# A change to a kernel

A Trainium2 kernel in raw Bass. Each change is traced through the code before it is run; then its result is given, and at the end why.

## The inputs

From the reference program:

~~~python
kernel_name = 'mk_seq_postln_d1_jaxref_r4_756a73'
_drawn_inputs = setup_inputs
def setup_inputs(seed: int=0):
    np.random.seed(seed)
    _w = jnp.asarray
    def _L0_attn_setup():
        import jax, jax.numpy as jnp
        from jax import lax
        import numpy as np
        DIM = 256
        HEADS = 16
        B, N = (2, 512)
        def sn_dense(x, W, u, sigma_param):
            v = lax.stop_gradient(W @ u)
            v = lax.stop_gradient(v / jnp.linalg.norm(v, ord=2))
            u2 = lax.stop_gradient(W.T @ v)
            u2 = lax.stop_gradient(u2 / jnp.linalg.norm(u2, ord=2))
            sigma = jnp.einsum('c,cd,d->', v, W, u2)
            return x @ (sigma_param[0] / sigma * W)
        key = jax.random.key(seed)
        ks = jax.random.split(key, 5)
        std = 0.1
        batch = jax.random.normal(ks[0], (B, N, DIM), dtype=jnp.float32)
        W_qkv = jax.random.normal(ks[1], (DIM, 3 * DIM), dtype=jnp.float32) * std
        W_proj = jax.random.normal(ks[2], (DIM, DIM), dtype=jnp.float32) * std
        u_qkv = jax.random.normal(ks[3], (3 * DIM,), dtype=jnp.float32)
        u_qkv = u_qkv / jnp.linalg.norm(u_qkv)
        u_proj = jax.random.normal(ks[4], (DIM,), dtype=jnp.float32)
        u_proj = u_proj / jnp.linalg.norm(u_proj)
        sigma_qkv = jnp.ones((1,), dtype=jnp.float32)
        sigma_proj = jnp.ones((1,), dtype=jnp.float32)
        return {'batch': batch, 'W_qkv': W_qkv, 'u_qkv': u_qkv, 'sigma_qkv': sigma_qkv, 'W_proj': W_proj, 'u_proj': u_proj, 'sigma_proj': sigma_proj}
    _L0_attn_in = _L0_attn_setup()
    def _L0_ffn_setup():
        import jax, jax.numpy as jnp
        import numpy as np
        FP8_MAX = 448.0
        key = jax.random.key(seed)
        k_x, k_w, k_b = jax.random.split(key, 3)
        B, S, IN, OUT = (4, 2048, 256, 256)
        x = jax.random.normal(k_x, (B, S, IN), dtype=jnp.float32)
        w_fp32 = jax.random.normal(k_w, (OUT, IN), dtype=jnp.float32)
        weight_fp8 = w_fp32.astype(jnp.float8_e4m3fn).astype(jnp.float32)
        bias = jax.random.normal(k_b, (OUT,), dtype=jnp.float32)
        input_scale = jnp.ones((1,), dtype=jnp.float32)
        weight_scale = jnp.ones((1,), dtype=jnp.float32)
        return {'x': x, 'weight_fp8': weight_fp8, 'bias': bias, 'input_scale': input_scale, 'weight_scale': weight_scale}
    _L0_ffn_in = _L0_ffn_setup()
    _d = {'L0_attn_batch': _L0_attn_in['batch'], 'L0_attn_W_qkv': _L0_attn_in['W_qkv'], 'L0_attn_u_qkv': _L0_attn_in['u_qkv'], 'L0_attn_sigma_qkv': _L0_attn_in['sigma_qkv'], 'L0_attn_W_proj': _L0_attn_in['W_proj'], 'L0_attn_u_proj': _L0_attn_in['u_proj'], 'L0_attn_sigma_proj': _L0_attn_in['sigma_proj'], 'L0_ffn_weight_fp8': _L0_ffn_in['weight_fp8'], 'L0_ffn_bias': _L0_ffn_in['bias'], 'L0_ffn_input_scale': _L0_ffn_in['input_scale'], 'L0_ffn_weight_scale': _L0_ffn_in['weight_scale']}
    _x0 = _d['L0_attn_batch']
    _d['L0_attn_batch'] = jax.random.normal(jax.random.fold_in(jax.random.key(seed), 1), (16, 1024, 256), dtype=_x0.dtype)
    del _x0
    return _d
def setup_inputs(seed=0):
    import zlib
    import numpy as np
    out = dict(_drawn_inputs(seed))
    spreads = {}
    factors = {}
    for name, (base, spread) in spreads.items():
        noise = np.random.default_rng([zlib.crc32(name.encode()), seed]).standard_normal(out[name].shape)
        drawn = base * np.exp(spread * noise) if base else spread * noise
        out[name] = jnp.asarray(drawn.astype(out[name].dtype))
    for name, factor in factors.items():
        out[name] = (out[name] * factor).astype(out[name].dtype)
    return out
~~~

## The kernel

This version passes the check below. Parts that the changes do not touch are left out, as marked.

~~~python
import concourse.bass as bass
from concourse import mybir
from contextlib import ExitStack
FP32 = mybir.dt.float32
BF16 = mybir.dt.bfloat16
U32 = mybir.dt.uint32
ALU = mybir.AluOpType
ACT = mybir.ActivationFunctionType
AX = mybir.AxisListType
P = 128
NB, N, D = 16, 1024, 256
H, HD = 16, 16
HG = 4
NG = H // HG
GD = HG * HD
HALF = 512
NT = N // P
HT = HALF // P
KC = D // P
SCALE = float(HD) ** -0.5
# ... lines 21 to 27 left out
ROWS = len(Q_PARTS) * HD
STACK = ROWS + 3
class Memory:
    def __init__(self, nc, ctx):
        self.nc, self.ctx = nc, ctx
    def sb(self, name, shape, dt=FP32):
        return self.ctx.enter_context(self.nc.sbuf_tensor(name, shape, dt))
    def ps(self, name, shape, dt=FP32):
        return self.ctx.enter_context(self.nc.psum_tensor(name, shape, dt))
    def sem(self, name):
        return self.ctx.enter_context(self.nc.semaphore(name))
def wait_apart(eng, passed, sem, value):
    eng.wait_ge(sem, value)
    eng.sem_inc(passed, 1)
def wait_past(eng, sem, value):
    if not isinstance(value, int) or value > 0:
        eng.wait_ge(sem, value)
def weights_block(nc, mem, W, A):
    with ExitStack() as ctx:
# ... lines 47 to 68 left out
        t_qkv = m.ps("t_qkv", [P, 2, HALF])
        t_proj = m.ps("t_proj", [P, HALF])
        n_ps = m.ps("n_ps", [P, HALF])
        ffn_ps = m.ps("ffn_ps", [P, KC, D])
        loaded = m.sem("w_loaded")
# ... lines 74 to 84 left out
        with nc.Block() as block:
            @block.sync
            def _(sp):
                for c in range(KC):
                    rows = slice(c * P, (c + 1) * P)
                    sp.dma_start(qkv_raw[:, c, :], A["W_qkv"][rows, :]).then_inc(loaded, 16)
                    sp.dma_start(proj_raw[:, c, :], A["W_proj"][rows, :]).then_inc(loaded, 16)
                    sp.dma_start(ffn_raw[:, c, :], A["weight"][rows, :]).then_inc(loaded, 16)
                sp.dma_start(u_qkv[:], A["u_qkv"].partition_broadcast(P)).then_inc(loaded, 16)
                sp.dma_start(u_proj[:], A["u_proj"].partition_broadcast(P)).then_inc(loaded, 16)
                for i, name in enumerate(("sigma_qkv", "sigma_proj", "input_scale", "weight_scale")):
                    sp.dma_start(scal[:, i:i + 1], A[name].partition_broadcast(P)).then_inc(loaded, 16)
                sp.dma_start(bias_row[:], A["bias"].partition_broadcast(1)).then_inc(loaded, 16)
                sp.wait_ge(parts_ready, 1)
                sp.wait_ge(consts, 4)
                for i in range(3):
                    sp.dma_start(W["bias3"][i:i + 1, :], bias_parts[0:1, i, :]).then_inc(bias_placed, 16)
                sp.wait_ge(bias_placed, 48)
            @block.gpsimd
            def _(pool):
                pool.memset(W["ident"][:], 0.0).then_inc(const_step, 1)
# ... lines 106 to 109 left out
                for mat in (W["ident"], W["ident_b"]):
# ... lines 111 to 123 left out
            def _(pe):
                pe.wait_ge(consts, 1)
                pe.wait_ge(loaded, 16 * loads)
                for o in range(KC):
                    for c in range(KC):
                        last = nc.tensor.transpose(ffn_ps[:, c, o * P:(o + 1) * P],
                                                   ffn_raw[:, o, c * P:(c + 1) * P], W["ident"][:])
# ... lines 131 to 145 left out
            def _(dve):
# ... lines 147 to 152 left out
                dve.wait_ge(loaded, 16 * loads)
                for i, (raw, u, n) in enumerate(((qkv_raw, u_qkv, 3 * D), (proj_raw, u_proj, D))):
                    for c in range(KC):
                        step(nc.vector.tensor_tensor_reduce(
                            out=product[:, 0:n], in0=raw[:, c, :], in1=u[:], scale=1.0, scalar=0.0,
                            op0=ALU.mult, op1=ALU.add, accum_out=wu[:, i, c:c + 1]))
                for i in range(2):
                    for c in range(KC):
                        nc.vector.tensor_copy(wu_wide[:, i, c, :], wu[:, i, c:c + 1].to_broadcast([P, P]))
                nc.vector.tensor_tensor(wu_sq[:], wu[:], wu[:], ALU.mult).then_inc(wu_ready, 1)
                dve.wait_ge(ffn_t_ready, 1)
                step(nc.vector.tensor_scalar(ffn_t[:], ffn_ps[:], scal[:, 3:4], scal[:, 2:3], ALU.mult, ALU.mult))
# ... lines 165 to 173 left out
                nc.vector.reciprocal(W["inv_input_scale"][:], scal[:, 2:3])
# ... lines 175 to 179 left out
                step(nc.vector.tensor_tensor_reduce(
                    out=product[:, 0:3 * D], in0=wtwu[:, 0:3 * D], in1=wtwu[:, 0:3 * D], scale=1.0, scalar=0.0,
                    op0=ALU.mult, op1=ALU.add, accum_out=norms[:, 0:1]))
                step(nc.vector.tensor_tensor_reduce(
                    out=product[:, 0:D], in0=wtwu[:, 3 * D:4 * D], in1=wtwu[:, 3 * D:4 * D], scale=1.0, scalar=0.0,
                    op0=ALU.mult, op1=ALU.add, accum_out=norms[:, 1:2]))
                step(nc.vector.reciprocal(ratio[:], norms[:, 0:2]))
                nc.vector.tensor_tensor(ratio[:], ratio[:], norms[:, 2:4], ALU.mult).then_inc(ratio_ready, 1)
                dve.wait_ge(root_ready, 1)
                step(nc.vector.tensor_tensor(coef[:], coef[:], scal[:, 0:2], ALU.mult))
                for c in range(KC):
                    for part in range(2):
                        nc.vector.tensor_scalar(
                            W["qk"][:, c, :, part * GD:(part + 1) * GD],
                            qkv_raw[:, c, part * D:(part + 1) * D].rearrange("p (g d) -> p g d", g=NG),
                            coef[:, 0:1], None, ALU.mult)
                    nc.vector.tensor_scalar(W["v"][:, c, :], qkv_raw[:, c, 2 * D:3 * D], coef[:, 0:1], None, ALU.mult)
                    nc.vector.tensor_scalar(W["proj"][:, c, :], proj_raw[:, c, :], coef[:, 1:2], None, ALU.mult)
def project_block(nc, W, A, S, nb):
    with ExitStack() as ctx:
        m = Memory(nc, ctx)
        x_in = [m.sb(f"p_x{h}", [P, HT, D]) for h in range(2)]
        x_t = [m.sb(f"p_xt{h}", [P, KC, HALF]) for h in range(2)]
        parts = [m.sb(f"p_parts{h}", [P, 3, NG, HALF], BF16) for h in range(2)]
        left = [m.sb(f"p_left{i}", [P, HALF]) for i in range(2)]
        v_out = [m.sb(f"p_v{h}", [P, NG, HT, GD]) for h in range(2)]
        xt_ps = [m.ps(f"p_xtp{c}", [P, HALF]) for c in range(KC)]
        qk_ps = [m.ps(f"p_qkp{i}", [P, HALF]) for i in range(2)]
        v_ps = [m.ps(f"p_vp{i}", [P, HT // 2, D]) for i in range(2)]
# ... lines 209 to 221 left out
        with nc.Block() as block:
            @block.sync
            def _(sp):
                def load(b, h):
                    rows = A["x"][bass.ds(b * N + h * HALF, HALF), :]
                    sp.dma_start(x_in[h][:], rows.rearrange("(t p) d -> p t d", p=P)).then_inc(x_loaded[h], 16)
                def store(n, b, h):
                    cols = slice(h * HALF, (h + 1) * HALF)
                    sp.wait_ge(lo_ready, NG * (n + 1))
                    for part in range(3):
                        sp.dma_start(S["qk"][bass.ds(b, 1), :, part, :, cols].rearrange("a g r n -> r (a g) n"),
                                     parts[h][:, part]).then_inc(stored[h], 16)
                    sp.wait_ge(v_copied, 2 * n + 2)
                    sp.dma_start(
                        S["v"][bass.ds(b, 1), :, :, h * HT * GD:(h + 1) * HT * GD].rearrange("a g p n -> p (a g) n"),
                        v_out[h][:].rearrange("p g t d -> p g (t d)")).then_inc(stored[h], 16)
                for h in range(2):
                    sp.sem_inc(stored[h], 16)
                    load(0, h)
                with sp.Fori(0, nb - 1) as b:
                    for h in range(2):
                        sp.wait_ge(xt_ready, KC * (2 * b + h + 1))
                        load(b + 1, h)
                        store(2 * b + h, b, h)
                for h in range(2):
                    store(2 * nb - 2 + h, nb - 1, h)
                for h in range(2):
                    sp.wait_ge(stored[h], stores * nb + 16)
            @block.tensor
            def _(pe):
                def transpose_x(n, b, h):
                    pe.wait_ge(x_loaded[h], 16 * (b + 1))
                    for c in range(KC):
                        wait_past(pe, (xt_by_act, xt_by_dve)[c], n)
                        for t in range(HT):
                            last = nc.tensor.transpose(xt_ps[c][:, t * P:(t + 1) * P],
                                                       x_in[h][:, t, c * P:(c + 1) * P], W["ident"][:])
# ... lines 259 to 280 left out
                with pe.Fori(1, nb - 1) as b:
                    for h in range(2):
                        half(2 * b + h, b, h)
                half(2 * nb - 2, nb - 1, 0)
                half(2 * nb - 1, nb - 1, 1, last_half=True)
            def over_halves(eng, half):
                for h in range(2):
                    half(h, 0, h)
                with eng.Fori(1, nb) as b:
# ... lines 290 to 292 left out
            def _(act):
                def copy_xt(n, h):
                    act.wait_ge(xt_ready, KC * n + 1)
                    wait_past(act, v_copied, 2 * (n - 1))
                    nc.scalar.activation(x_t[h][:, 0, :], xt_ps[0][:], ACT.Copy).then_inc(xt_by_act, 1)
                def half(n, b, h):
                    copy_xt(n, h)
                    wait_past(act, stored[h], stores * b + 16)
                    for g in range(NG):
                        act.wait_ge(qk_ready, NG * n + g + 1)
                        nc.scalar.activation(parts[h][:, 0, g, :], qk_ps[g % 2][:], ACT.Copy).then_inc(hi_ready, 1)
                        act.wait_ge(left_ready, NG * n + g + 1)
                        nc.scalar.activation(parts[h][:, 1, g, :], left[g % 2][:], ACT.Copy).then_inc(mid_ready, 1)
                over_halves(act, half)
            @block.vector
            def _(dve):
                def half(n, b, h):
                    dve.wait_ge(xt_ready, KC * n + 2)
                    nc.vector.tensor_copy(x_t[h][:, 1, :], xt_ps[1][:]).then_inc(xt_by_dve, 1)
                    if not isinstance(n, int) or n > 0:
# ... lines 313 to 326 left out
                copy_v(2 * nb - 1, nb - 1, 1)
# ... lines 328 to 335 left out
                over_halves(pool, half)
STEPS = [(c, kt) for c in range(2) for kt in range(HT * (c + 1))]
NS = len(STEPS)
FIRST = {c: STEPS.index((c, 0)) for c in range(2)}
# ... lines 340 to 345 stand in the diff
    c, kt = STEPS[s]
    return kt >= HT * c
N_DIAG = sum(diagonal(s) for s in range(NS))
def diag_index(s):
    return sum(diagonal(i) for i in range(s))
def step_columns(s):
    c, kt = STEPS[s]
    first = max(c * HALF, kt * P)
    return first, (c + 1) * HALF - first
def maxima_jobs():
    out = []
    for qt in range(NT):
        keys = (qt + 1) * P
# ... lines 359 to 380 stand in the diff
            out.append(("split", e[1], 0, e[3]))
        if e[0] == "max" and e[2] == len(MAXIMA) - 1:
# ... lines 383 to 389 stand in the diff
    jobs_spent = steps_spent = 0
    out = [("begin", u, 0)]
    def lay_jobs():
        nonlocal jobs_spent
# ... lines 394 to 401 stand in the diff
                out.append((kind, u + du, x))
    for s in range(NS):
        if s == SPREAD_AT:
            out.append(("spread", u, 0))
        for pair in range(2):
            out.append(("scores", u, s, pair))
            steps_spent += step_columns(s)[1]
            lay_jobs()
        if s >= LAG or not first:
            behind = (s - LAG) % NS
# ... lines 412 to 417 stand in the diff
    return out
def attend_block(nc, W, S, nb):
    loops = nb - 1
    with ExitStack() as ctx:
        m = Memory(nc, ctx)
        q_stack = [m.sb(f"a_q{i}", [P, HG, N], BF16) for i in range(NG)]
        k_stack = [m.sb(f"a_k{i}", [P, HG, N], BF16) for i in range(NG)]
        v_in = [m.sb(f"a_vin{i}", [P, NT, GD]) for i in range(2)]
        v_ones = [m.sb(f"a_v{i}", [P, NT, HG, 2 * HD]) for i in range(2)]
        probs = [m.sb(f"a_probs{i}", [P, HG, HALF]) for i in range(PROBS)]
        neg_max = m.sb("a_neg_max", [P, NT, HG])
        neg_part = m.sb("a_neg_part", [P, 2, HT, HG])
        neg_left = m.sb("a_neg_left", [P, 2, HT, HG])
# ... lines 431 to 438 stand in the diff
        stack_loaded = [m.sem(f"a_stack_loaded{i}") for i in range(NG)]
        v_loaded = [m.sem(f"a_v_loaded{i}") for i in range(2)]
        scores_ready = m.sem("a_scores_ready")
        exp_done = m.sem("a_exp_done")
        causal_done = m.sem("a_causal_done")
        values_done = m.sem("a_values_done")
        evacuated = m.sem("a_evacuated")
        ring_full = m.sem("a_ring_full")
        ring_free = m.sem("a_ring_free")
        maxima_ready = m.sem("a_maxima_ready")
# ... lines 449 to 455 stand in the diff
        v_ones_ready = m.sem("a_v_ones_ready")
        stack_load = 16 * (len(Q_PARTS) + len(K_PARTS))
        shift_load = 16 * HG
        prologue = [("begin", -1, 0), ("spread", -1, 0)]
        prologue += [("max", 0, i) for i in range(MAXIMA_HALF + 3)] + [("shift", 0, 0)]
        prologue += [("max", 0, i) for i in range(MAXIMA_HALF + 3, len(MAXIMA))]
        prologue += group_events(0, first=True)
# ... lines 463 to 469 stand in the diff
        assert at_next - at_loop == NG * JOBS and NG * JOBS % RING == 0
        def run(eng, handle):
            for e in prologue:
                handle(e, 0)
            with eng.Fori(0, loops) as it:
                for e in body:
                    handle(e, it)
            for e in epilogue:
                handle(e, loops)
        with nc.Block() as block:
            @block.sync
            def _(sp):
                def load_group(u, it):
                    b, g, buf = it + u // NG, u % NG, u % NG
                    for r in range(len(Q_PARTS)):
                        rows = slice(r * HD, (r + 1) * HD)
                        for stack, part, first in ((k_stack, K_PARTS[r], GD), (q_stack, Q_PARTS[r], 0)):
                            src = S["qk"][bass.ds(b, 1), g, part, first:first + GD, :]
                            sp.dma_start(stack[buf][rows, :, :], src.rearrange("a (h d) n -> (a d) h n", h=HG)
                                         ).then_inc(stack_loaded[buf], 16)
                    if u >= 2 or not isinstance(it, int) or it > 0:
                        sp.wait_ge(v_spread, NG * it + u - 1)
                    src = S["v"][bass.ds(b, 1), g].rearrange("a p n -> (a p) n")
                    sp.dma_start(v_in[u % 2][:].rearrange("p t d -> p (t d)"), src).then_inc(v_loaded[u % 2], 16)
                def handle(e, it):
                    kind, u, x = e[:3]
                    if kind == "begin":
# ... lines 497 to 500 left out
                        elif not (isinstance(it, int) and it == loops and ahead >= NG):
                            if isinstance(it, int) and it == 0 and u < 1:
                                load_group(ahead, it)
                            else:
                                sp.wait_ge(scores_ready, 2 * NS * (NG * it + u - 1) + 1)
                                load_group(ahead, it)
                    if kind == "shift":
                        sp.wait_ge(ring_free, NG * JOBS * it + e[3] + 1)
# ... lines 509 to 522 stand in the diff
                    kind, u, x = e[:3]
                    group = NG * it + u
                    buf = u % NG
                    start_of_all = isinstance(it, int) and it == 0 and u == 0
                    if kind == "scores":
                        s, pair = x, e[3]
                        first, cols = step_columns(s)
                        c, kt = STEPS[s]
                        if isinstance(it, int) and it == 0 and s == 0 and pair == 0:
                            pe.wait_ge(k_ones_ready, NG)
                            pe.wait_ge(v_ones_ready, 1)
                        if kt == 0 and pair == 0:
                            pe.wait_ge(shift_loaded[c], shift_load * (group + 1))
                        if not (start_of_all and s == 0):
                            pe.wait_ge(exp_done, 2 * NS * group + 2 * s + pair - 1)
                        for i in range(2):
                            h = 2 * pair + i
                            last = nc.tensor.matmul(s_ps[pair][:, i, 0:cols],
                                                    k_stack[buf][0:STACK, h, kt * P:(kt + 1) * P],
                                                    q_stack[buf][0:STACK, h, first:first + cols],
                                                    start=True, stop=True)
                        last.then_inc(scores_ready, 1)
                    if kind == "values":
                        s = x
                        c, kt = STEPS[s]
                        first, cols = step_columns(s)
                        if s == 0:
                            pe.wait_ge(v_spread, group + 1)
                        if kt == 0 and not (start_of_all and c == 0):
                            pe.wait_ge(evacuated, 2 * group + c)
                        pe.wait_ge(exp_done, 2 * NS * group + 2 * s + 2)
                        if diagonal(s):
                            pe.wait_ge(causal_done, N_DIAG * group + diag_index(s) + 1)
                        at = first - c * HALF
                        for h in range(HG):
                            last = nc.tensor.matmul(pv_ps[32 * h:32 * h + 32, at:at + cols],
# ... lines 559 to 565 stand in the diff
                            pe.wait_ge(ring_free, number - RING + 1)
                    if kind == "max":
                        if x == 0:
                            pe.wait_ge(stack_loaded[buf], stack_load * (it + u // NG + 1))
                        qt, h0, heads, k0, n = MAXIMA[x]
                        for h in range(heads):
                            masked = k0 + n == (qt + 1) * P
                            last = nc.tensor.matmul(bank[:, h * n:(h + 1) * n],
                                                    q_stack[buf][0:ROWS, h0 + h, qt * P:(qt + 1) * P],
                                                    k_stack[buf][0:ROWS, h0 + h, k0:k0 + n],
                                                    start=True, stop=not masked)
                            if masked:
                                last = nc.tensor.matmul(bank[:, (h + 1) * n - P:(h + 1) * n], W["ident_b"][:],
                                                        W["causal"][:], start=False, stop=True)
                        last.then_inc(ring_full, 1)
                    if kind == "shift":
                        pe.wait_ge(split_step, 4 * (2 * group + x + 1))
                        for t in range(HT):
                            last = nc.tensor.transpose(bank[:].bitcast(BF16)[0:3 * HG, t * P:(t + 1) * P],
# ... lines 585 to 596 stand in the diff
                def handle(e, it):
                    kind, u, x = e[:3]
                    group = NG * it + u
                    start_of_all = isinstance(it, int) and it == 0 and u == 0
                    if kind == "scores":
                        s, pair = x, e[3]
                        _, cols = step_columns(s)
                        act.wait_ge(scores_ready, 2 * NS * group + 2 * s + pair + 1)
                        if pair == 0 and not (start_of_all and s < PROBS):
                            act.wait_ge(values_done, NS * group + s - PROBS + 1)
                        nc.scalar.activation(probs[s % PROBS][:, 2 * pair:2 * pair + 2, 0:cols],
                                             s_ps[pair][:, :, 0:cols], ACT.Exp, scale=SCALE).then_inc(exp_done, 1)
                    if kind == "evacuate":
# ... lines 610 to 616 stand in the diff
                                         W["ones_b"][ROWS:STACK, 0:1].unsqueeze(2).to_broadcast([3, HG, N]),
                                         ACT.Copy).then_inc(k_ones_ready, 1)
                run(act, handle)
            @block.vector
            def _(dve):
                def handle(e, it):
# ... lines 623 to 629 stand in the diff
                    if kind == "max":
                        qt, h0, heads, k0, n = MAXIMA[x]
                        if qt == 0 and not start_of_all:
                            dve.wait_ge(split_step, 4 * (2 * group - 1))
                        heads_of = slice(h0, h0 + heads)
                        to = neg_max[:, qt, heads_of] if qt < HT else neg_part[:, k0 // HALF, qt - HT, heads_of]
                        nc.vector.tensor_reduce(to, bank[:, 0:heads * n].rearrange("p (h k) -> p h k", h=heads),
                                                AX.X, ALU.max, negate=True).then_inc(ring_free, 1)
                        if x == len(MAXIMA) - 1:
                            if not start_of_all:
                                dve.wait_ge(split_step, 4 * 2 * group)
                            dve.wait_ge(ring_free, number + 1)
                            nc.vector.tensor_tensor(neg_max[:, HT:NT, :], neg_part[:, 0], neg_part[:, 1],
                                                    ALU.min).then_inc(maxima_ready, 1)
                    if kind == "shift":
                        if not start_of_all:
# ... lines 646 to 661 stand in the diff
            @block.gpsimd
            def _(pool):
                def handle(e, it):
                    kind, u, x = e[:3]
                    group = NG * it + u
                    start_of_all = isinstance(it, int) and it == 0 and u == 0
                    if kind == "spread" and not (isinstance(it, int) and it == loops and u == NG - 1):
                        if not (isinstance(it, int) and it == 0 and u < 1):
                            pool.wait_ge(values_done, NS * group)
                        wait_apart(pool, passed, v_loaded[(u + 1) % 2], 16 * (NG // 2 * it + (u + 1) // 2 + 1))
                        nc.gpsimd.tensor_copy(v_ones[(u + 1) % 2][:, :, :, 0:HD],
                                              v_in[(u + 1) % 2][:].rearrange("p t (h d) -> p t h d", h=HG)
                                              ).then_inc(v_spread, 1)
                    if kind == "scores" and e[3] == 1 and diagonal(x):
                        wait_apart(pool, passed, exp_done, 2 * NS * group + 2 * x + 2)
                        block_ = probs[x % PROBS][:, :, 0:P]
                        nc.gpsimd.affine_select(out=block_, in_=block_, compare_op=ALU.is_ge, fill=0.0, base=0,
                                                pattern=[[0, HG], [1, P]], channel_multiplier=-1
                                                ).then_inc(causal_done, 1)
                    if kind == "split":
                        steps = 4 * (2 * group + x)
                        if not start_of_all:
                            pool.wait_ge(shift_loaded[x], shift_load * group)
                        if x == 0:
                            wait_apart(pool, passed, ring_free, NG * JOBS * it + e[3] + 1)
                        else:
                            wait_apart(pool, passed, maxima_ready, group + 1)
                        tiles = slice(x * HT, (x + 1) * HT)
                        part = [shift[:, tiles, :, i] for i in range(3)]
                        nc.gpsimd.tensor_copy(part[0], neg_max[:, tiles]).then_inc(split_step, 1)
                        pool.wait_ge(split_step, steps + 1)
                        nc.gpsimd.tensor_tensor(neg_left[:, x], neg_max[:, tiles], part[0],
                                                ALU.subtract).then_inc(split_step, 1)
                        wait_apart(pool, passed, split_step, steps + 2)
# ... lines 696 to 710 stand in the diff
        x1 = [m.sb(f"f_x1{h}", [P, HT, D]) for h in two]
        scaled = [m.sb(f"f_scaled{h}", [P, HT, D]) for h in two]
        clipped = [m.sb(f"f_clipped{h}", [P, HT, D]) for h in two]
        power = m.sb("f_power", [P, HT, D])
        magic = [m.sb(f"f_magic{h}", [P, HT, D]) for h in two]
        shifted = m.sb("f_shifted", [P, HT, D])
        x_q = [m.sb(f"f_xq{h}", [P, HT, D], BF16) for h in two]
        x_qt = [m.sb(f"f_xqt{h}", [P, KC, HALF], BF16) for h in two]
        y2 = [m.sb(f"f_y2{h}", [P, HT, D]) for h in two]
        result = [m.sb(f"f_result{h}", [P, HT, D]) for h in two]
        stats = [m.sb(f"f_stats{i}", [P, HT, 6]) for i in two]
        mean_var = [m.sb(f"f_mv{i}", [P, HT, 2]) for i in two]
        var_eps = [m.sb(f"f_ve{i}", [P, HT]) for i in two]
# ... lines 724 to 737 stand in the diff
        mv_ready = [m.sem(f"f_mv_ready{i}") for i in two]
        eps_added = [m.sem(f"f_eps_added{i}") for i in two]
        rstd_ready = [m.sem(f"f_rstd_ready{i}") for i in two]
        x1_ready = m.sem("f_x1_ready")
        scaled_ready = m.sem("f_scaled_ready")
# ... lines 743 to 751 left out
        offset_ready = [m.sem(f"f_offset_ready{i}") for i in two]
        result_ready = m.sem("f_result_ready")
        stored = [m.sem(f"f_stored{h}") for h in two]
        def run(eng, parts):
            most = 3
            def turn(b, h):
                for ahead, function in parts:
                    n = 2 * b + h + ahead
                    if not isinstance(n, int) or 0 <= n < 2 * nb:
                        function(n, b + (h + ahead) // 2, (h + ahead) % 2)
            for i in range(-most, 2):
                turn(i // 2, i % 2)
            with eng.Fori(1, nb - 2) as b:
                for h in two:
                    turn(b, h)
            for i in range(2 * nb - 4, 2 * nb + 1):
                turn(i // 2, i % 2)
        with nc.Block() as block:
            @block.sync
            def _(sp):
                def load(n, b, h):
# ... lines 773 to 794 stand in the diff
                                                    W["proj"][:, c, :], start=c == 0, stop=c == KC - 1)
                    last.then_inc(proj_ready, 1)
                def transpose_rounded(n, b, h):
                    wait_past(pe, qt_copied, n)
# ... lines 799 to 804 left out
                def linear(n, b, h):
                    wait_past(pe, y2_ready, n)
                    pe.wait_ge(qt_copied, n + 1)
                    for t in range(HT):
                        nc.tensor.matmul(ffn_ps[:, t, :], W["ones_b"][:], W["bias3"][:], start=True, stop=False)
                        for c in range(KC):
                            for part in range(3):
                                last = nc.tensor.matmul(ffn_ps[:, t, :], x_qt[h][:, c, t * P:(t + 1) * P],
# ... lines 813 to 826 stand in the diff
                    for t in range(HT):
                        last = nc.scalar.activation(x1[h][:, t, :], y1[h][:, t, :], ACT.Identity,
                                                    scale=rstd[0][:, t:t + 1], bias=offset[0][:, t:t + 1])
                    last.then_inc(x1_ready, 1)
                def scale_input(n, b, h):
                    act.wait_ge(x1_ready, n + 1)
                    wait_past(act, clipped_ready, n - 1)
                    nc.scalar.activation(scaled[h][:], x1[h][:], ACT.Copy, scale=W["inv_input_scale"][:, 0:1]
                                         ).then_inc(scaled_ready, 1)
                def copy_rounded(n, b, h):
                    act.wait_ge(qt_ready, n + 1)
                    nc.scalar.activation(x_qt[h][:], q_ps[:], ACT.Copy).then_inc(qt_copied, 1)
                def second_normalise(n, b, h):
                    act.wait_ge(offset_ready[1], n + 1)
                    act.wait_ge(stored[h], 16 * b + 16)
                    for t in range(HT):
                        last = nc.scalar.activation(result[h][:, t, :], y2[h][:, t, :], ACT.Identity,
                                                    scale=rstd[1][:, t:t + 1], bias=offset[1][:, t:t + 1])
                    last.then_inc(result_ready, 1)
# ... lines 846 to 852 stand in the diff
            @block.vector
            def _(dve):
                def row_stats(y, i, n):
                    for t in range(HT):
# ... lines 857 to 870 left out
                def add_attention(n, b, h):
                    dve.wait_ge(proj_ready, n + 1)
                    wait_past(dve, x1_ready, n - 1)
                    nc.vector.tensor_tensor(y1[h][:], proj_ps[:], x_in[h][:], ALU.add).then_inc(y1_ready, 1)
                def find_magic(n, b, h):
# ... lines 876 to 883 left out
                    nc.vector.tensor_scalar(magic[h][:], power[:], ROUND_TO_4_BITS, FP8_MIN_NORMAL * ROUND_TO_4_BITS,
                                            ALU.mult, ALU.max).then_inc(magic_ready, 1)
# ... lines 886 to 889 left out
                for h in two:
                    dve.sem_inc(stored[h], 16)
                run(dve, [(-1, add_linear), (-1, second_stats), (2, add_attention), (1, find_magic),
                          (2, first_stats)])
            @block.gpsimd
            def _(pool):
                def norm(i, n, used):
# ... lines 897 to 900 left out
                    nc.gpsimd.tensor_tensor(neg_mean[i][:], mean_var[i][:, :, 0], W["minus_one"][:], ALU.mult
# ... lines 902 to 906 left out
                    nc.gpsimd.tensor_tensor(offset[i][:], neg_mean[i][:], rstd[i][:], ALU.mult
# ... lines 908 to 920 left out
                run(pool, [(1, first_norm), (0, take_magic), (-1, second_norm), (1, add_magic)])
def layer_program(nc, x, W_qkv, u_qkv, sigma_qkv, W_proj, u_proj, sigma_proj, weight, bias, input_scale,
                  weight_scale, result, nb=NB):
    A = {"x": x.rearrange("b n d -> (b n) d"), "W_qkv": W_qkv, "u_qkv": u_qkv, "sigma_qkv": sigma_qkv,
         "W_proj": W_proj, "u_proj": u_proj, "sigma_proj": sigma_proj, "weight": weight, "bias": bias,
         "input_scale": input_scale, "weight_scale": weight_scale,
         "result": result.rearrange("b n d -> (b n) d")}
# ... lines 928 to 934 stand in the diff
        W = {
            "qk": m.sb("w_qk", [P, KC, NG, P]),
            "v": m.sb("w_v", [P, KC, D]),
            "proj": m.sb("w_proj", [P, KC, D]),
# ... lines 939 to 941 left out
            "ident": m.sb("w_ident", [P, P]),
# ... lines 943 to 950 left out
        project_block(nc, W, A, S, nb)
        attend_block(nc, W, S, nb)
        finish_block(nc, W, A, S, nb)
# ... lines 954 to 956 left out
def kernel(**inputs):
# ... lines 958 to 962 left out
    for name in INPUTS:
        a = np.ascontiguousarray(inputs[name])
        arrays[name] = a
        args.append(nc.dram_tensor(name, a.shape, mybir.dt.from_np(a.dtype), kind="ExternalInput").ap())
    args.append(nc.dram_tensor("result", [NB, N, D], FP32, kind="ExternalOutput").ap())
# ... lines 968 to 970 left out
~~~

## The check

Each version is built for the chip and then run in the instruction-level simulator with its race detector on. The run must end, and the outputs must be finite and agree with the reference within bounds. A version can fail by a data race, a semaphore race, a deadlock, NaN or inf, wrong values, a read of memory that it has not written, or a refusal by the build. The simulator fills memory that was never written with NaN and refuses most reads of bytes that still belong to an earlier tile. The race detector takes semaphore waits and drains, with what follows from them, as order. Queue order serves between TensorE's matmuls and transposes, except in the row-tile case below; on another engine it does not order a compute instruction's write after an earlier compute instruction's read, whatever the distance. It also counts as data races, when nothing orders them, two engines on one PSUM bank and 32-partition quadrant, reads included; two matmuls from different row tiles of one tiling mode into one bank and quadrant; and two Pool instructions in which different Q7 cores both read or both write the same 16 partitions, the cores being counted from each operand's start partition. A wait on an engine's compute instruction covers its earlier compute instructions. Most reads of SBUF or PSUM bytes last written under another tensor's name are refused, padding included.

## Change 1, to the kernel above

~~~diff
--- before.py
+++ after.py
@@ -340,6 +340,7 @@
 LAST = {c: FIRST[c] + HT * (c + 1) - 1 for c in range(2)}
 PROBS = 4
 LAG = 2
+DIVIDE_AFTER = 2
 SPREAD_AT = 5
 RING = 3
 def diagonal(s):
@@ -359,22 +360,22 @@
         for k0 in range(0, keys, HALF):
             n = min(HALF, keys - k0)
             per = min(HG, HALF // n)
+            if k0 and per == 2:
+                per = 1
             out += [(qt, h, per, k0, n) for h in range(0, HG, per)]
     return out
 MAXIMA = maxima_jobs()
 MAXIMA_HALF = sum(qt < HT for qt, *_ in MAXIMA)
 def job_list():
     out = [("max", 1, i) for i in range(len(MAXIMA))]
-    out.insert(23, ("out", 0, 0))
     out.insert(MAXIMA_HALF + 3, ("shift", 1, 0))
-    out.insert(10, ("out", -1, 1))
     out.insert(3, ("shift", 0, 1))
     return out
 JOBS = len(job_list())
 def number_jobs(events, start):
     out = []
     for e in events:
-        if e[0] in ("max", "shift", "out"):
+        if e[0] in ("max", "shift"):
             e, start = e + (start,), start + 1
         out.append(e)
         if e[0] == "max" and e[2] == MAXIMA_HALF - 1:
@@ -383,7 +384,7 @@
             out.append(("split", e[1], 1, e[3]))
     return out, start
 def group_events(u, first=False, last=False):
-    cost = {"max": lambda i: MAXIMA[i][2] * MAXIMA[i][4] + 64, "out": lambda c: 700, "shift": lambda c: 350}
+    cost = {"max": lambda i: MAXIMA[i][2] * MAXIMA[i][4] + 64, "shift": lambda c: 350}
     todo = job_list()
     jobs_cost = sum(cost[kind](x) for kind, _, x in todo)
     steps_cost = sum(3 * step_columns(s)[1] for s in range(NS))
@@ -394,8 +395,6 @@
         while todo and jobs_spent * steps_cost <= steps_spent * jobs_cost:
             kind, du, x = todo[0]
             missing = (du < 0 and first) or (du > 0 and last)
-            if kind == "out" and not missing and ("evacuate", u + du, x) not in out:
-                break
             todo.pop(0)
             jobs_spent += cost[kind](x)
             if not missing:
@@ -412,6 +411,8 @@
             du = 0 if s >= LAG else -1
             out.append(("values", u + du, behind))
             out += [("evacuate", u + du, c) for c in range(2) if behind == LAST[c]]
+            out += [("divide", u + du, c) for c in range(2) if (behind - DIVIDE_AFTER) % NS == LAST[c]
+                    and (s >= LAG + DIVIDE_AFTER or not first)]
         steps_spent += step_columns(s)[1]
     steps_spent = steps_cost + 1
     lay_jobs()
@@ -431,8 +432,8 @@
         shift = m.sb("a_shift", [P, NT, HG, 3], BF16)
         shift_t = [m.sb(f"a_shift_t{c}", [HG * 3, HALF], BF16) for c in range(2)]
         out_t = [m.sb(f"a_out_t{c}", [P, HALF]) for c in range(2)]
-        inv_sum = [m.sb(f"a_inv{c}", [P, HT, HG]) for c in range(2)]
-        out_n = [m.sb(f"a_out_n{c}", [P, HT, HG, HD]) for c in range(2)]
+        sums = [m.sb(f"a_sums{c}", [P, HALF]) for c in range(2)]
+        out_n = [m.sb(f"a_out_n{c}", [P, HALF]) for c in range(2)]
         s_ps = [m.ps(f"a_s{i}", [P, 2, HALF]) for i in range(2)]
         pv_ps = m.ps("a_pv", [P, HALF])
         ring = [m.ps(f"a_ring{i}", [P, HALF]) for i in range(RING)]
@@ -449,7 +450,9 @@
         split_step = m.sem("a_split_step")
         shift_loaded = [m.sem(f"a_shift_loaded{c}") for c in range(2)]
         v_spread = m.sem("a_v_spread")
-        inv_ready = m.sem("a_inv_ready")
+        sums_moved = [m.sem(f"a_sums_moved{c}") for c in range(2)]
+        sums_ones = m.sem("a_sums_ones")
+        divided = m.sem("a_divided")
         out_stored = [m.sem(f"a_out_stored{c}") for c in range(2)]
         passed = m.sem("a_passed")
         k_ones_ready = m.sem("a_k_ones_ready")
@@ -463,7 +466,7 @@
         body = [e for u in range(1, NG + 1) for e in group_events(u)]
         epilogue = [e for u in range(1, NG) for e in group_events(u, last=u == NG - 1)]
         epilogue += [("values", NG - 1, s) for s in range(NS - LAG, NS)]
-        epilogue += [("evacuate", NG - 1, 1), ("out", NG - 1, 1)]
+        epilogue += [("evacuate", NG - 1, 1), ("divide", NG - 1, 1)]
         prologue, at_loop = number_jobs(prologue, 0)
         body, at_next = number_jobs(body, at_loop)
         epilogue, _ = number_jobs(epilogue, at_loop)
@@ -509,14 +512,26 @@
                         for h in range(HG):
                             sp.dma_start(q_stack[u % NG][ROWS:STACK, h, x * HALF:(x + 1) * HALF],
                                          shift_t[x][3 * h:3 * h + 3, :]).then_inc(shift_loaded[x], 16)
-                    if kind == "out":
-                        sp.wait_ge(ring_free, NG * JOBS * it + e[3] + 1)
+                    group = NG * it + u
+                    if kind == "evacuate":
+                        sp.wait_ge(evacuated, 2 * group + x + 1)
+                        if not (isinstance(it, int) and it == 0 and u == 0):
+                            sp.wait_ge(divided, 2 * group + x)
+                        elif x == 0:
+                            sp.wait_ge(sums_ones, 1)
+                        for h in range(HG):
+                            sp.dma_start(sums[x][32 * h:32 * h + HD, :],
+                                         out_t[x][32 * h + HD:32 * h + 2 * HD, :]).then_inc(sums_moved[x], 16)
+                    if kind == "divide":
+                        sp.wait_ge(divided, 2 * group + x + 2)
                         b, g = it + u // NG, u % NG
-                        dst = S["out"][bass.ds(b, 1), x, :, :, g * GD:(g + 1) * GD].rearrange("a p t n -> (a p) t n")
-                        sp.dma_start(dst, out_n[x][:].rearrange("p t h d -> p t (h d)")).then_inc(out_stored[x], 16)
+                        for h in range(HG):
+                            row = g * GD + h * HD
+                            dst = S["out"][bass.ds(b, 1), x, row:row + HD, :].rearrange("a d n -> (a d) n")
+                            sp.dma_start(dst, out_n[x][32 * h:32 * h + HD, :]).then_inc(out_stored[x], 16)
                 run(sp, handle)
                 for c in range(2):
-                    sp.wait_ge(out_stored[c], 16 * NG * nb + 16)
+                    sp.wait_ge(out_stored[c], 16 * HG * NG * nb + 16)
             @block.tensor
             def _(pe):
                 def handle(e, it):
@@ -559,7 +574,7 @@
                                                     v_ones[u % 2][:, kt, h, :], probs[s % PROBS][:, h, 0:cols],
                                                     start=kt == 0, stop=s == LAST[c])
                         last.then_inc(values_done, 1)
-                    if kind in ("max", "shift", "out"):
+                    if kind in ("max", "shift"):
                         number = NG * JOBS * it + e[3]
                         bank = ring[e[3] % RING]
                         if not (isinstance(number, int) and number < RING):
@@ -585,12 +600,6 @@
                                                        shift[:, x * HT + t, :, :].rearrange("p h k -> p (h k)"),
                                                        W["ident_b"][:])
                         last.then_inc(ring_full, 1)
-                    if kind == "out":
-                        pe.wait_ge(evacuated, 2 * group + x + 1)
-                        for t in range(HT):
-                            last = nc.tensor.transpose(bank[:, t * P:(t + 1) * P], out_t[x][:, t * P:(t + 1) * P],
-                                                       W["ident"][:])
-                        last.then_inc(ring_full, 1)
                 run(pe, handle)
             @block.scalar
             def _(act):
@@ -610,7 +619,7 @@
                         c = x
                         act.wait_ge(values_done, NS * group + LAST[c] + 1)
                         if not start_of_all:
-                            act.wait_ge(inv_ready, 2 * group + c)
+                            act.wait_ge(divided, 2 * group + c)
                         nc.scalar.activation(out_t[c][:], pv_ps[:], ACT.Copy).then_inc(evacuated, 1)
                 for i in range(NG):
                     nc.scalar.activation(k_stack[i][ROWS:STACK, :, :],
@@ -623,7 +632,7 @@
                     kind, u, x = e[:3]
                     group = NG * it + u
                     start_of_all = isinstance(it, int) and it == 0 and u == 0
-                    if kind in ("max", "shift", "out"):
+                    if kind in ("max", "shift"):
                         number = NG * JOBS * it + e[3]
                         bank = ring[e[3] % RING]
                         dve.wait_ge(ring_full, number + 1)
@@ -646,16 +655,7 @@
                             dve.wait_ge(shift_loaded[x], shift_load * group)
                         nc.vector.tensor_copy(shift_t[x][:], bank[:].bitcast(BF16)[0:3 * HG, 0:HALF]
                                               ).then_inc(ring_free, 1)
-                    if kind == "out":
-                        view = bank[:].rearrange("p (t h d) -> p t h d", t=HT, h=HG)
-                        nc.vector.reciprocal(inv_sum[x][:], view[:, :, :, HD]).then_inc(inv_ready, 1)
-                        if not start_of_all:
-                            dve.wait_ge(out_stored[x], 16 * group + 16)
-                        dve.wait_ge(inv_ready, 2 * group + x + 2)
-                        nc.vector.tensor_tensor(out_n[x][:], view[:, :, :, 0:HD],
-                                                inv_sum[x][:].unsqueeze(3).to_broadcast([P, HT, HG, HD]),
-                                                ALU.mult).then_inc(ring_free, 1)
-                dve.sem_inc(inv_ready, 1)
+                dve.sem_inc(divided, 1)
                 for c in range(2):
                     dve.sem_inc(out_stored[c], 16)
                 run(dve, handle)
@@ -696,15 +696,22 @@
                         nc.gpsimd.tensor_copy(part[1], neg_left[:, x]).then_inc(split_step, 1)
                         pool.wait_ge(split_step, steps + 3)
                         nc.gpsimd.tensor_tensor(part[2], neg_left[:, x], part[1], ALU.subtract).then_inc(split_step, 1)
+                    if kind == "divide":
+                        if not start_of_all:
+                            pool.wait_ge(out_stored[x], 16 * HG * group + 16)
+                        pool.wait_ge(sums_moved[x], 16 * HG * (group + 1))
+                        nc.gpsimd.tensor_tensor(out_n[x][:], out_t[x][:], sums[x][:], ALU.divide).then_inc(divided, 1)
                 for i in range(2):
                     last = nc.gpsimd.memset(v_ones[i][:, :, :, HD:2 * HD], 1.0)
                 last.then_inc(v_ones_ready, 1)
+                for c in range(2):
+                    last = nc.gpsimd.memset(sums[c][:], 1.0)
+                last.then_inc(sums_ones, 1)
                 run(pool, handle)
 def finish_block(nc, W, A, S, nb):
     with ExitStack() as ctx:
         m = Memory(nc, ctx)
         two = range(2)
-        o_in = [m.sb(f"f_o{h}", [P, HT, D]) for h in two]
         x_in = [m.sb(f"f_x{h}", [P, HT, D]) for h in two]
         o_t = [m.sb(f"f_ot{h}", [P, KC, HALF]) for h in two]
         y1 = [m.sb(f"f_y1{h}", [P, HT, D]) for h in two]
@@ -724,14 +731,11 @@
         rstd = [m.sb(f"f_rstd{i}", [P, HT]) for i in two]
         neg_mean = [m.sb(f"f_neg_mean{i}", [P, HT]) for i in two]
         offset = [m.sb(f"f_offset{i}", [P, HT]) for i in two]
-        o_ps = [m.ps(f"f_ops{c}", [P, HALF]) for c in range(KC)]
         proj_ps = m.ps("f_projps", [P, HT, D])
         q_ps = m.ps("f_qps", [P, KC, HALF], BF16)
         ffn_ps = m.ps("f_ffnps", [P, HT, D])
         passed = m.sem("f_passed")
         loaded = [m.sem(f"f_loaded{h}") for h in two]
-        ot_ready = m.sem("f_ot_ready")
-        ot_copied = m.sem("f_ot_copied")
         proj_ready = m.sem("f_proj_ready")
         y1_ready = m.sem("f_y1_ready")
         stats_ready = [m.sem(f"f_stats_ready{i}") for i in two]
@@ -773,22 +777,14 @@
                     wait_past(sp, y1_ready, n - 1)
                     src = A["x"][bass.ds(b * N + h * HALF, HALF), :]
                     sp.dma_start(x_in[h][:], src.rearrange("(t p) d -> p t d", p=P)).then_inc(loaded[h], 16)
-                    src = S["out"][bass.ds(b, 1), h].rearrange("a p t d -> (a p) t d")
-                    sp.dma_start(o_in[h][:], src).then_inc(loaded[h], 16)
+                    src = S["out"][bass.ds(b, 1), h].rearrange("a (c p) n -> (a p) c n", p=P)
+                    sp.dma_start(o_t[h][:], src).then_inc(loaded[h], 16)
                 run(sp, [(3, load)])
             @block.tensor
             def _(pe):
-                def transpose_output(n, b, h):
-                    pe.wait_ge(loaded[h], 32 * (b + 1))
-                    wait_past(pe, ot_copied, KC * n)
-                    for c in range(KC):
-                        for t in range(HT):
-                            last = nc.tensor.transpose(o_ps[c][:, t * P:(t + 1) * P],
-                                                       o_in[h][:, t, c * P:(c + 1) * P], W["ident"][:])
-                        last.then_inc(ot_ready, 1)
                 def project(n, b, h):
                     wait_past(pe, y1_ready, n)
-                    pe.wait_ge(ot_copied, KC * (n + 1))
+                    pe.wait_ge(loaded[h], 32 * (b + 1))
                     for t in range(HT):
                         for c in range(KC):
                             last = nc.tensor.matmul(proj_ps[:, t, :], o_t[h][:, c, t * P:(t + 1) * P],
@@ -813,14 +809,9 @@
                                                         W["ffn"][:, part, c, :], start=False,
                                                         stop=(c, part) == (KC - 1, 2))
                     last.then_inc(ffn_ready, 1)
-                run(pe, [(2, project), (0, transpose_rounded), (3, transpose_output), (0, linear)])
+                run(pe, [(2, project), (0, transpose_rounded), (0, linear)])
             @block.scalar
             def _(act):
-                def copy_output(n, b, h):
-                    wait_past(act, proj_ready, n - 1)
-                    for c in range(KC):
-                        act.wait_ge(ot_ready, KC * n + c + 1)
-                        nc.scalar.activation(o_t[h][:, c, :], o_ps[c][:], ACT.Copy).then_inc(ot_copied, 1)
                 def first_normalise(n, b, h):
                     act.wait_ge(offset_ready[0], n + 1)
                     wait_past(act, y2_ready, n - 1)
@@ -846,7 +837,7 @@
                     act.wait_ge(result_ready, n + 1)
                     dst = A["result"][bass.ds(b * N + h * HALF, HALF), :]
                     act.dma_start(dst.rearrange("(t p) d -> p t d", p=P), result[h][:]).then_inc(stored[h], 16)
-                run(act, [(1, first_normalise), (1, scale_input), (0, copy_rounded), (3, copy_output),
+                run(act, [(1, first_normalise), (1, scale_input), (0, copy_rounded),
                           (-1, second_normalise)])
                 for h in two:
                     act.wait_ge(stored[h], 16 * nb + 16)
@@ -928,7 +919,7 @@
     S = {
         "qk": nc.dram_tensor("scratch_qk", [nb, NG, 3, P, N], BF16, kind="Internal").ap(),
         "v": nc.dram_tensor("scratch_v", [nb, NG, P, NT * GD], FP32, kind="Internal").ap(),
-        "out": nc.dram_tensor("scratch_out", [nb, 2, P, HT, D], FP32, kind="Internal").ap(),
+        "out": nc.dram_tensor("scratch_out", [nb, 2, D, HALF], FP32, kind="Internal").ap(),
     }
     with ExitStack() as ctx:
         m = Memory(nc, ctx)
~~~

### Trace

1. The hunks in order:
 - `DIVIDE_AFTER = 2` is a new constant used by `group_events`.
 - `maxima_jobs` splits heads singly where `k0 and per == 2`. `job_list` and `number_jobs` lose "out".
 - `group_events` loses the "out" cost and its break, and gains "divide" events.
 - Buffers: `inv_sum` goes, `sums` [P, 512] x2 arrives, `out_n` becomes [P, 512] x2.
 - Semaphores: `inv_ready` goes; `sums_moved[2]`, `sums_ones` and `divided` arrive. The epilogue ends with `("divide", NG - 1, 1)`.
 - SP: "evacuate" issues 4 DMAs from `out_t` to `sums`; "divide" issues 4 DMAs from `out_n` to `S["out"]`. The final wait is `16 * HG * NG * nb + 16`.
 - PE loses the output transpose. ACT waits on `divided` in "evacuate". DVE loses reciprocal and multiply, and seeds `divided` with 1.
 - Pool gains the divide and the memset of `sums`.
 - `finish_block` loads `o_t` directly; `o_in`, `o_ps`, `ot_ready` and `ot_copied` go. `scratch_out` becomes [nb, 2, D, HALF].

2. Job count. `MAXIMA` for qt 0 to 3 gives 1 + 2 + 4 + 4 = 11, so `MAXIMA_HALF` is 11. qt 4 gives 4 + 1 = 5. qt 5 gives 4 + 4 = 8, since n = 256 now goes head by head. qt 6 and qt 7 give 8 each. The total is 40. With two shifts, `JOBS` = 42, the same as the old 38 + 4. `NG * JOBS` = 168, and 168 % 3 = 0. The prologue holds 40 + 1 jobs plus 42 in group 0, so `at_loop` = 83. The body is 4 x 42 = 168, so the assert holds. Ring slots stay aligned across trips.

3. Does the per-head split reach the right columns of `neg_part`? For qt 5 and k0 = 512, `heads_of` is `slice(h0, h0 + 1)` and h0 runs 0 to 3, so all four heads are written. The masked block is at columns n - P to n of the bank, which is right with h = 0. This closes.

4. Operands and space. The divide on Pool reads `out_t[x]` and `sums[x]` and writes `out_n[x]`, all SBUF, so the PSUM ban is not touched. PSUM in the attend block is 4 + 1 + 3 = 8 banks, unchanged. SBUF grows by about 6 KiB per partition. The large printed items (stacks 64 KiB, probs 32 KiB, `v_ones` 8 KiB, `v_in` 4 KiB) leave wide room under the 208 KiB that the Trainium skill's "SBUF — State Buffer" gives as usable. Whether Pool takes `ALU.divide` at the build is not stated by the Trainium skill; nothing printed speaks against it.

5. First writers of `sums`. Pool memsets both tiles to 1.0, and the last memset increments `sums_ones`. SP waits for it at evacuate (0, 0) and stays behind that wait for later events. The DMA overwrites rows 32h to 32h + 15, and rows 32h + 16 to 32h + 31 keep 1.0. Thus the full-tile divide reads no unwritten bytes. `out_t` is written on all 128 partitions from `pv_ps`, whose four matmuls write 32 rows each.

6. Placement of "divide". The steps are 4 for c = 0 and 8 for c = 1, so NS = 12, `LAST[0]` = 3, `LAST[1]` = 11. The code has `behind = (s - LAG) % NS` and `du = 0 if s >= LAG else -1`.
 - Evacuate c = 0: behind = 3, s = 5, du = 0, owner u.
 - Evacuate c = 1: behind = 11, s = 1, du = -1, owner u - 1.
 - Divide c = 0: `(behind - 2) % 12 == 3` gives behind = 5, s = 7, du = 0, owner u.
 - Divide c = 1: `(behind - 2) % 12 == 11` gives behind = 1, s = 3. Here s >= 2, so du = 0 and the owner is u.

7. Is owner u right for divide c = 1? The chunk evacuated two value steps earlier, at s = 1, was that of u - 1. The guard `(s >= LAG + DIVIDE_AFTER or not first)` drops the event at s = 3 in the first group, which fits an owner of u - 1. But the tuple is `("divide", u + du, c)` with du = 0. In group u the event is labelled (u, 1), while chunk (u, 1) is evacuated only at s = 1 of group u + 1. The label is a full group early.

8. Running it. The prologue emits evacuate (0, 0), then divide (0, 0). Pool skips `out_stored` at the start, waits `sums_moved[0]` >= 64, divides, and `divided` goes from 1 to 2. SP waits `divided` >= 0 + 0 + 2 and stores. Divide (0, 1) is absent from the prologue.
 First loop trip, it = 0, u = 1:
 - s = 1: evacuate (0, 1). ACT waits `divided` >= 1, which is met. SP waits `evacuated` >= 2 and `divided` >= 1, then moves the sums, so `sums_moved[1]` reaches 64.
 - s = 3: divide (1, 1), group = 1. Pool runs `pool.wait_ge(out_stored[x], 16 * HG * group + 16)`, that is `out_stored[1]` >= 80.

9. Who can raise `out_stored[1]` to 80? DVE seeds it with 16. The only other increments are SP's four stores under a "divide" event with x = 1. The first such event is this same (1, 1), and SP first waits `divided` >= 2 * 1 + 1 + 2 = 5. `divided` stands at 2, and only Pool's divide raises it. Pool waits for SP's stores, and SP waits for Pool's divide.

10. Would other waits free it? Even past the first wait, Pool needs `sums_moved[1]` >= 64 * 2 = 128. The second set of moves comes from evacuate (1, 1), after this divide in SP's own order. Divide (1, 0) at s = 7 lies behind the blocked event on both queues. Nothing can deliver (0, 1).

11. Does another fault come earlier? ACT's rewrite of `out_t[0]` at evacuate (1, 0) waits for `divided` >= 2, which covers Pool's read, and Pool had waited for the `sums` DMA that read `out_t[0]`. The `sums[0]` rewrite by SP waits on the same count. Each store and move wait uses full totals of four DMAs, 64 per group, so no partial DMA count satisfies one. No race shows before the stall.

12. The remaining places. Output rows `g * GD + h * HD` with 16 rows each cover 256 = D, and `(c p) n -> p c n` in the load matches the old `o_t` layout. `loaded[h]` still gets two DMAs, 32 per trip. `o_t` reuse by load n waits on `y1_ready` n - 1, which follows the project that read the same half two turns earlier. These close, though the finish block is never reached.

13. Weighing. The `u + du` label on divide c = 1 blocks Pool on `out_stored[1]` >= 80 and SP on `divided` >= 5 in the first trip, on every schedule. The small rival is a build refusal of the divide on Pool. The forecast is a deadlock early in the attend block.

Verdict before the run: it deadlocks (chance of passing: 3 in 100).

### Result

The version was refused by the build.

~~~text
AssertionError: tensor_tensor on nc.gpsimd: divide with in0 dt.float32, in1 dt.float32 and out dt.float32 has no Pool-engine datapath: with a floating-point out the Pool engine runs only pow, or add, subtract and mult on floating-point inputs (neuron-cc: NCC_IBIR766 "the Pool engine only supports pow/add/subtract/mult for float TensorTensor", or NCC_IXCG966 / NCC_IXCG083 when in0 is a 32- or 64-bit integer); use nc.vector.tensor_tensor
  line 662, in attend_block: @block.gpsimd
  line 710, in _: run(pool, handle)
  line 476, in run: handle(e, 0)
  line 703, in handle: nc.gpsimd.tensor_tensor(out_n[x][:], out_t[x][:], sums[x][:], ALU.divide).then_inc(divided, 1)
~~~

## Trying a fix

The message refuses ALU.divide in a Pool tensor_tensor with float32 inputs and output: that engine runs only pow, add, subtract and mult there. Line 703 is the new divide into out_n, first built from the prologue, which holds divide (0, 0). This repair puts the quotient on another engine. The Vector engine is named by the message, did the removed normalising and already seeds divided and out_stored, so the counts stay as they are. The refusal hides the fault of steps 7 to 9: at s = 3 the value step 1 belongs to u, but the step two earlier, 11, belongs to u - 1, so the label must be u - 1. Its owner test has to use LAG + DIVIDE_AFTER, as the guard for the first group already does.

~~~diff
--- before.py
+++ after.py
@@ -412,5 +412,6 @@
             out.append(("values", u + du, behind))
             out += [("evacuate", u + du, c) for c in range(2) if behind == LAST[c]]
-            out += [("divide", u + du, c) for c in range(2) if (behind - DIVIDE_AFTER) % NS == LAST[c]
+            divide_du = 0 if s >= LAG + DIVIDE_AFTER else -1
+            out += [("divide", u + divide_du, c) for c in range(2) if (behind - DIVIDE_AFTER) % NS == LAST[c]
                     and (s >= LAG + DIVIDE_AFTER or not first)]
         steps_spent += step_columns(s)[1]
@@ -656,4 +657,9 @@
                         nc.vector.tensor_copy(shift_t[x][:], bank[:].bitcast(BF16)[0:3 * HG, 0:HALF]
                                               ).then_inc(ring_free, 1)
+                    if kind == "divide":
+                        if not start_of_all:
+                            dve.wait_ge(out_stored[x], 16 * HG * group + 16)
+                        dve.wait_ge(sums_moved[x], 16 * HG * (group + 1))
+                        nc.vector.tensor_tensor(out_n[x][:], out_t[x][:], sums[x][:], ALU.divide).then_inc(divided, 1)
                 dve.sem_inc(divided, 1)
                 for c in range(2):
@@ -697,9 +703,4 @@
                         pool.wait_ge(split_step, steps + 3)
                         nc.gpsimd.tensor_tensor(part[2], neg_left[:, x], part[1], ALU.subtract).then_inc(split_step, 1)
-                    if kind == "divide":
-                        if not start_of_all:
-                            pool.wait_ge(out_stored[x], 16 * HG * group + 16)
-                        pool.wait_ge(sums_moved[x], 16 * HG * (group + 1))
-                        nc.gpsimd.tensor_tensor(out_n[x][:], out_t[x][:], sums[x][:], ALU.divide).then_inc(divided, 1)
                 for i in range(2):
                     last = nc.gpsimd.memset(v_ones[i][:, :, :, HD:2 * HD], 1.0)
~~~

The Vector engine takes the division, and divide (0, 1) now follows evacuate (0, 1), waiting for out_stored[1] >= 16 and sums_moved[1] >= 64, both reachable. The divided count then rises in chunk order, 2, 3, 4, as its waiters expect. The new risk is a cycle through the Vector queue, but every divide wait rests on earlier events. No buffer or PSUM bank is added. A fault in left-out lines remains possible, with small weight. Chance of passing: 87 in 100.

The patched version was refused by the build.

~~~text
DOES NOT COMPILE: (TensorTensor: I-5546)Source Kernel "kernel:"File "kernel.py",line 663 [INTERNAL_ERROR] [NCC_IXCG966] Instruction engine check failed (DVE)
 6# 0x000055F90F8EF59B in bin/walrus_driver
[cut]
~~~

### A second try, on top of the first

The run shows that the first try's cause was right about Pool, but its patch fell short: it trusted the Vector engine with the same operation. The message names a TensorTensor and a failed DVE engine check at line 663, inside attend_block; its tail is cut. Its one new Vector tensor_tensor is the ALU.divide that the patch put there, and every other printed one uses mult, add, subtract or min, so the divide operation itself is refused. The repair needs operations that the passing kernel already built: its "out" job took nc.vector.reciprocal, waited for inv_ready and multiplied. Here the reciprocal can be taken in place in sums, since its constant rows stay 1.0 and the others are moved in afresh. A dependent Vector read needs a wait, so inv_ready returns without its seed, with target 2 * group + x + 1.

~~~diff
--- before.py
+++ after.py
@@ -455,4 +455,5 @@
         sums_ones = m.sem("a_sums_ones")
         divided = m.sem("a_divided")
+        inv_ready = m.sem("a_inv_ready")
         out_stored = [m.sem(f"a_out_stored{c}") for c in range(2)]
         passed = m.sem("a_passed")
@@ -658,8 +659,10 @@
                                               ).then_inc(ring_free, 1)
                     if kind == "divide":
+                        dve.wait_ge(sums_moved[x], 16 * HG * (group + 1))
+                        nc.vector.reciprocal(sums[x][:], sums[x][:]).then_inc(inv_ready, 1)
                         if not start_of_all:
                             dve.wait_ge(out_stored[x], 16 * HG * group + 16)
-                        dve.wait_ge(sums_moved[x], 16 * HG * (group + 1))
-                        nc.vector.tensor_tensor(out_n[x][:], out_t[x][:], sums[x][:], ALU.divide).then_inc(divided, 1)
+                        dve.wait_ge(inv_ready, 2 * group + x + 1)
+                        nc.vector.tensor_tensor(out_n[x][:], out_t[x][:], sums[x][:], ALU.mult).then_inc(divided, 1)
                 dve.sem_inc(divided, 1)
                 for c in range(2):
~~~

Reciprocal and multiply both stand in the passing kernel, so the engine check should be met. The multiply waits for its own reciprocal, and SP refills sums only after divided covers that multiply, so writing in place is ordered. The chunk order gives inv_ready 1, 2, 3, matching its targets. One semaphore is added and no buffer. The remaining risk is a fault never yet run, in the layout or the corrected schedule. Chance of passing: 88 in 100.

The patched version passed the check.

The pass bears out reciprocal and multiply, with the corrected label, in the simulator; the patched version was not run on a chip. The patch cures the fault for the check but gives up Pool's divide, whose work is now on the Vector queue. The label hunk was not run alone, so its need rests on the count. The first forecast's "The Vector engine takes the division" was refuted. The second cause's list "mult, add, subtract or min" is wrong in one entry: the printed `ALU.subtract` calls are on `nc.gpsimd`, none on the Vector engine.

## Why change 1 failed

The first message gives the rule for Pool; the second run shows that the Vector engine's `tensor_tensor` has no divide on these operands either. Before the change, `nc.vector.reciprocal` and an `ALU.mult` formed the quotient.

The hidden second fault has its own rule: an event that consumes a chunk carries the group of the value steps that filled it, so its `du` follows `behind - DIVIDE_AFTER`, not `behind`.

On a chip. The build refuses this version, so no program exists and nothing reaches a chip.

The trace in hindsight. Step 4 went wrong. It asked whether Pool takes `ALU.divide`, answered that "nothing printed speaks against it", and went on, so step 13 ranked the refusal as a "small rival". The code offered a hint: the `tensor_tensor` operations on `nc.gpsimd` in the printed lines are only `ALU.subtract` and `ALU.mult`, and the kernel normalised on the vector engine, with `nc.vector.reciprocal` and a multiply. An operation new to its engine was an open question of build legality, and a refusal at the build comes before any stall.

The first try met the same question one engine further on: the message's advice to use `nc.vector.tensor_tensor` did not make `ALU.divide` legal there.

Steps 6 to 10 hold on a recount: chunk (u - 1, 1) is labelled (u, 1), and neither queue can pass that event. That deadlock was not run. The patched version corrects the label and ran to its end.

To carry over. When a change gives an engine an ALU operation that the kernel has not used there, settle whether that engine runs it on those dtypes before tracing semaphores: float `ALU.divide` in a `tensor_tensor` was refused at the build on Pool and on the Vector engine, and a refusal precedes any deadlock.
